# A change to a kernel

A Trainium2 kernel in Tile for eight cores. Each change is traced through the code before it is run; then its result is given, and at the end why.

## The inputs

From the reference program:

~~~python
kernel_name = 'mk_decoder_postln_d1_seqx_r4_f38077'
~~~

The reference program's inputs, by name, type and shape, before any split over the cores:

~~~text
x: bfloat16 [1, 2048, 256]
ctx_768: bfloat16 [1, 1601, 192]
L0_attn_Wr: bfloat16 [1024, 256]
L0_attn_br: bfloat16 [1024]
L0_attn_Wk: bfloat16 [1024, 256]
L0_attn_bk: bfloat16 [1024]
L0_attn_Wv: bfloat16 [1024, 256]
L0_attn_bv: bfloat16 [1024]
L0_attn_Wo: bfloat16 [256, 1024]
L0_attn_bo: bfloat16 [256]
L0_attn_time_decay: bfloat16 [1024]
L0_attn_U: bfloat16 [1024]
L0_xattn_ln1_g: bfloat16 [256]
L0_xattn_ln1_b: bfloat16 [256]
L0_xattn_ln2_g: bfloat16 [192]
L0_xattn_ln2_b: bfloat16 [192]
L0_xattn_Wq: bfloat16 [256, 256]
L0_xattn_bq: bfloat16 [256]
L0_xattn_Wk: bfloat16 [192, 256]
L0_xattn_bk: bfloat16 [256]
L0_xattn_Wv: bfloat16 [192, 256]
L0_xattn_bv: bfloat16 [256]
L0_xattn_Wo: bfloat16 [256, 256]
L0_xattn_bo: bfloat16 [256]
L0_ffn_w1: bfloat16 [1024, 256]
L0_ffn_conv_w: bfloat16 [1024, 1, 3]
L0_ffn_conv_b: bfloat16 [1024]
L0_ffn_w2: bfloat16 [256, 1024]
~~~

## The kernel

This version passes the check below.

~~~python
import math
import concourse.tile as tile
from concourse import bass, mybir
from concourse.masks import make_identity
AF = mybir.ActivationFunctionType
ALU = mybir.AluOpType
AX = mybir.AxisListType
F32 = mybir.dt.float32
BF = mybir.dt.bfloat16
F16 = mybir.dt.float16
CORES = ("core_a", "core_b", "hbm")
EPS = 1e-5
_E = math.exp(-1.0 / 12.0)
EPS_R = _E / 2.0
EPS_K = _E + 0.3 * 1.0 / 11.0
EPS_V = _E
E_LO = math.exp(-20.0)
E_HI = math.exp(10.0)
RND = 1536.0
def input_shard_spec():
    return {
        "L0_ffn_w1": (CORES, None),
        "L0_ffn_conv_w": (CORES, None, None),
        "L0_ffn_w2": (None, CORES),
    }
def kernel(tc, ins, outs):
    nc = tc.nc
    G = [list(range(8))]
    v, a, g, pe, sp = nc.vector, nc.scalar, nc.gpsimd, nc.tensor, nc.sync
    x_in = ins["x"][0]
    ctx = ins["ctx_768"][0]
    S = 1601
    ET = mybir.EngineType
    with tc.sbuf_pool(name="sb", bufs=1) as sb, tc.psum_pool(name="ps", bufs=8) as psp, tc.manual_schedule(
        engines={ET.PE, ET.DVE, ET.Activation, ET.SP, ET.Pool}
    ):
        def st(shape, dt, name):
            return sb.tile(shape, dt, name=name)
        def bank(shape, dt=F32):
            return psp.tile(shape, dt, name="b", tag="b")
        why = "pid < 8, and the factor (pid < 6) keeps the rows inside the context"
        pid_a = a.partition_id()
        x_nat = st([128, 2, 256], BF, "x_nat")
        x_ext = st([86, 3, 256], BF, "x_ext")
        xs = (pid_a > 0) * (pid_a * 256 - 1 - (pid_a > 6))
        xs = nc.s_assert_within(xs, 0, 2048 - 258, skip_runtime_bounds_check_because="pid < 8")
        a.dma_start(out=x_ext[:], in_=x_in[bass.ds(xs, 258), :].rearrange("(i p) c -> p i c", p=86))
        rows = st([64, 1024], BF, "rows")
        brr = st([128, 1024], BF, "brr")
        v.memset(rows[:], 0.0)
        ones = st([128, 512], BF, "ones")
        v.memset(ones[:], 1.0)
        v.memset(brr[:], 0.0)
        row = lambda n: ins[n][:].unsqueeze(0)
        a.preload_act_table_set("exp_and_others")
        a.dma_start(out=x_nat[:], in_=x_in[bass.ds(pid_a * 256, 256), :].rearrange("(i p) c -> p i c", p=128))
        wkT = st([128, 2, 1024], BF, "wkT")
        wvT = st([128, 2, 1024], BF, "wvT")
        wrT = st([128, 2, 1024], BF, "wrT")
        woT = st([128, 8, 256], BF, "woT")
        wq = st([128, 2, 256], BF, "wq")
        wqT = st([128, 2, 256], BF, "wqT")
        wkxT = st([128, 2, 256], BF, "wkxT")
        wvxT = st([128, 2, 192], BF, "wvxT")
        wvx = st([128, 2, 256], BF, "wvx")
        wox = st([128, 2, 256], BF, "wox")
        sp.dma_start(out=rows[0:64:32, :], in_=row("L0_attn_bk").to_broadcast([2, 1024]))
        sp.dma_start_transpose(out=wkT[:], in_=ins["L0_attn_Wk"][:, :])
        sp.dma_start_transpose(out=wvT[:], in_=ins["L0_attn_Wv"][:, :])
        sp.dma_start_transpose(out=wrT[:], in_=ins["L0_attn_Wr"][:, :])
        sp.dma_start_transpose(out=woT[:], in_=ins["L0_attn_Wo"][:, :])
        wkx = st([96, 2, 256], BF, "wkx")
        sp.dma_start(out=wq[:], in_=ins["L0_xattn_Wq"][:, :].rearrange("(c p) n -> p c n", p=128))
        sp.dma_start(out=wkx[:], in_=ins["L0_xattn_Wk"][:, :].rearrange("(c p) n -> p c n", p=96))
        sp.dma_start(out=wvx[:, 0, :], in_=ins["L0_xattn_Wv"][0:128, :])
        sp.dma_start(out=wvx[0:64, 1, :], in_=ins["L0_xattn_Wv"][128:192, :])
        sp.dma_start(out=wox[:], in_=ins["L0_xattn_Wo"][:, :].rearrange("(c p) n -> p c n", p=128))
        idb = st([128, 128], BF, "idb")
        make_identity(nc, idb[:])
        ioi = st([64, 256], mybir.dt.int32, "ioi")
        g.iota(ioi[:], pattern=[[1, 256]], base=-255, channel_multiplier=0)
        iop = st([64, 1], mybir.dt.int32, "iop")
        g.iota(iop[:], pattern=[[1, 1]], base=0, channel_multiplier=1)
        g.dma_start(out=rows[2:64:32, :], in_=row("L0_attn_time_decay").to_broadcast([2, 1024]))
        g.dma_start(out=rows[3:64:32, :], in_=row("L0_attn_time_decay").to_broadcast([2, 1024]))
        g.dma_start(out=rows[4:64:32, :], in_=row("L0_attn_bv").to_broadcast([2, 1024]))
        g.dma_start(out=rows[1:64:32, :], in_=row("L0_attn_U").to_broadcast([2, 1024]))
        pid_g = g.partition_id()
        c_nat = st([128, 2, 192], BF, "c_nat")
        def crows(full, last):
            val = (pid_g < 6) * (pid_g * 256 + (full - last)) + last
            return nc.s_assert_within(val, 0, last, skip_runtime_bounds_check_because=why)
        vecB = st([12, 128], BF, "vecB")
        col = lambda n, lo, k: ins[n][lo : lo + k * 128].rearrange("(r c) -> r c", c=128)
        g.dma_start(out=c_nat[0:65, 0, :], in_=ctx[bass.ds(crows(0, 1536), 65), :])
        g.dma_start(out=c_nat[65:128, 0, :], in_=ctx[bass.ds(crows(65, 1538), 63), :])
        g.dma_start(out=c_nat[:, 1, :], in_=ctx[bass.ds(crows(128, 1473), 128), :])
        w1s = st([128, 256], BF, "w1s")
        w2s = st([128, 2, 128], BF, "w2s")
        cws = st([128, 3], BF, "cws")
        g.dma_start(out=w1s[:], in_=ins["L0_ffn_w1"][:, :])
        g.dma_start(out=w2s[:], in_=ins["L0_ffn_w2"][:, :].rearrange("(c p) h -> p c h", p=128))
        g.dma_start(out=brr[0:1, :], in_=row("L0_attn_br"))
        g.dma_start(out=cws[:], in_=ins["L0_ffn_conv_w"][:, :, :].rearrange("h o k -> h (o k)"))
        dup = lambda n: ins[n][128:192].unsqueeze(0).to_broadcast([2, 64])
        g.dma_start(out=vecB[0:2, :], in_=col("L0_xattn_ln1_g", 0, 2))
        g.dma_start(out=vecB[2:4, :], in_=col("L0_xattn_ln1_b", 0, 2))
        g.dma_start(out=vecB[4:6, :], in_=col("L0_xattn_bq", 0, 2))
        g.dma_start(out=vecB[6:8, :], in_=col("L0_xattn_bv", 0, 2))
        sp.dma_start(out=vecB[8:9, :], in_=col("L0_xattn_ln2_g", 0, 1))
        sp.dma_start(out=vecB[9:10, :].rearrange("o (r c) -> o r c", r=2), in_=dup("L0_xattn_ln2_g").unsqueeze(0))
        sp.dma_start(out=vecB[10:11, :], in_=col("L0_xattn_ln2_b", 0, 1))
        sp.dma_start(out=vecB[11:12, :].rearrange("o (r c) -> o r c", r=2), in_=dup("L0_xattn_ln2_b").unsqueeze(0))
        brow = st([1, 1536], BF, "brow")
        sp.dma_start(out=brow[:, 0:256], in_=row("L0_attn_bo"))
        sp.dma_start(out=brow[:, 256:512], in_=row("L0_xattn_bo"))
        sp.dma_start(out=brow[:, 512:1536], in_=row("L0_ffn_conv_b"))
        scratch = bank([128, 512])
        def spin(n, w=376):
            for _ in range(n):
                pe.matmul(scratch[:, 72 : 72 + w], lhsT=ones[:, 0:128], rhs=ones[:, 0:w], start=True, stop=True)
        spin(7)
        idh = st([128, 128], F16, "idh")
        v.tensor_copy(idh[:], idb[:])
        ones32 = st([128, 128], F32, "ones32")
        v.memset(ones32[:], 1.0)
        neghalf = st([128, 2], F32, "neghalf")
        v.memset(neghalf[:], -0.5)
        pid_v = v.partition_id()
        tab = st([128, 16], F32, "tab")
        v.memset(tab[:, 0:8], 1.0)
        v.memset(tab[:, 8:16], 0.0)
        wvo = st([128, 2, 256], BF, "wvo")
        bvo = st([128, 256], BF, "bvo")
        v.memset(wvo[64:128, 1, :], 0.0)
        v.memset(bvo[:], 0.0)
        vp = st([128, 2, 257], BF, "vp")
        v.memset(vp[:, :, 256:257], 1.0)
        hp = st([128, 10, 4], BF, "hp")
        v.memset(hp[:], 0.0)
        mask = st([128, 8], F32, "mask")
        v.tensor_copy(mask[:], tab[:, bass.ds(8 - pid_v, 8)])
        kc = st([64, 1], F32, "kc")
        k8 = st([64, 8], F32, "k8")
        v.tensor_scalar(iop[:], iop[:], 31, None, op0=ALU.bitwise_and)
        v.tensor_reduce(k8[:, 5:6], mask[0:64, :], axis=AX.X, op=ALU.add)
        v.tensor_copy(kc[:], iop[:])
        v.tensor_scalar(k8[:, 5:6], k8[:, 5:6], 256.0, -1792.0, op0=ALU.mult, op1=ALU.add)
        v.tensor_scalar(k8[:, 0:1], kc[:], 2.0, None, op0=ALU.is_lt)
        v.tensor_scalar(k8[:, 1:2], kc[:], 1.0, -1.0, op0=ALU.is_equal, op1=ALU.mult)
        v.tensor_scalar(k8[:, 2:3], kc[:], 2.0, k8[:, 5:6], op0=ALU.is_equal, op1=ALU.mult)
        v.tensor_scalar(k8[:, 3:4], kc[:], 3.0, None, op0=ALU.is_equal)
        lk = st([64, 128], BF, "lk")
        lw = st([64, 256], BF, "lw")
        lv = st([64, 128], BF, "lv")
        v.tensor_scalar(k8[:, 7:8], kc[:], 4.0, None, op0=ALU.is_equal)
        v.tensor_tensor(k8[:, 6:7], k8[:, 0:1], k8[:, 7:8], op=ALU.add)
        v.tensor_scalar(k8[:, 6:7], k8[:, 6:7], -3.0e38, None, op0=ALU.mult)
        v.tensor_tensor(k8[:, 4:5], k8[:, 1:2], k8[:, 2:3], op=ALU.add)
        v.tensor_scalar(lk[:], ones[0:64, 0:128], k8[:, 0:1], None, op0=ALU.mult)
        v.tensor_scalar(lv[:], ones[0:64, 0:128], k8[:, 7:8], None, op0=ALU.mult)
        xT = st([128, 2, 260], BF, "xT")
        v.memset(xT[:, :, 0:260:259], 0.0)
        xo = nc.s_assert_within(pid_v * 0 + 1 + (pid_v > 6) - (pid_v < 1), 0, 2, skip_runtime_bounds_check_because="pid < 8")
        pxt = bank([128, 2, 512], BF)
        for c in range(2):
            for i in range(3):
                pe.transpose(pxt[:, c, i * 86 : (i + 1) * 86], x_ext[:, i, c * 128 : (c + 1) * 128], idb[0:86, 0:86])
        spin(4)
        v.tensor_copy(xT[:, :, 1:259], pxt[:, :, 0:258])
        xd = st([128, 2, 256], BF, "xd")
        xk = st([128, 2, 256], BF, "xk")
        xv = st([128, 2, 256], BF, "xv")
        xr = st([128, 2, 256], BF, "xr")
        def interp(o, e, lo, hi):
            v.scalar_tensor_tensor(o[:, :, lo:hi], xd[:, :, lo:hi], float(e), xT[:, :, bass.ds(xo + (2 + lo), hi - lo)], op0=ALU.mult, op1=ALU.add)
        v.tensor_tensor(xd[:], xT[:, :, bass.ds(xo, 256)], xT[:, :, bass.ds(xo + 2, 256)], op=ALU.subtract)
        interp(xk, EPS_K, 0, 128)
        v.tensor_scalar(rows[:], rows[:], k8[:, 6:7], None, op0=ALU.max)
        interp(xk, EPS_K, 128, 256)
        interp(xv, EPS_V, 0, 128)
        v.tensor_scalar(lw[:], ioi[:], k8[:, 3:4], k8[:, 4:5], op0=ALU.mult, op1=ALU.add)
        interp(xv, EPS_V, 128, 256)
        eu = st([128, 2, 1024], BF, "eu")
        ee = st([128, 2, 1024], BF, "ee")
        vv = st([128, 2, 1024], BF, "vv")
        ev = st([128, 2, 1024], BF, "ev")
        euv = st([128, 2, 1024], BF, "euv")
        bsl = [slice(0, 512), slice(512, 1024)]
        tsl = [slice(0, 128), slice(128, 256)]
        zk, zv = {}, {}
        def k_mm(i):
            for b in range(2):
                zk[i, b] = bank([128, 512])
                for c in range(2):
                    pe.matmul(zk[i, b][:], lhsT=xk[:, c, tsl[i]], rhs=wkT[:, c, bsl[b]], start=(c == 0), stop=False)
            for b in range(2):
                r = slice(32 * b, 32 * b + 5)
                pe.matmul(zk[i, b][:], lhsT=lk[r, :], rhs=rows[r, bsl[b]], start=False, stop=True)
        def w_mm(i):
            for b in range(2):
                r = slice(32 * b, 32 * b + 5)
                pe.matmul(zk[i, b][:], lhsT=lw[r, tsl[i]], rhs=rows[r, bsl[b]], start=False, stop=True, skip_group_check=True)
        def v_mm(i):
            for b in range(2):
                zv[i, b] = bank([128, 512])
                for c in range(2):
                    pe.matmul(zv[i, b][:], lhsT=xv[:, c, tsl[i]], rhs=wvT[:, c, bsl[b]], start=(c == 0), stop=False)
            for b in range(2):
                r = slice(32 * b, 32 * b + 5)
                pe.matmul(zv[i, b][:], lhsT=lv[r, :], rhs=rows[r, bsl[b]], start=False, stop=True)
        def clip(t, i):
            v.tensor_scalar(t[:, i, :], t[:, i, :], E_HI, E_LO, op0=ALU.min, op1=ALU.max)
        cst = st([128, 2, 6], F32, "cst")
        cmv = st([128, 2, 2], F32, "cmv")
        cve = st([128, 2], F32, "cve")
        crs = st([128, 2], F32, "crs")
        tots = st([128, 18], F32, "tots")
        k_mm(0)
        for b in range(2):
            a.activation(eu[:, 0, bsl[b]], zk[0, b][:], AF.Exp)
        k_mm(1)
        for b in range(2):
            a.activation(eu[:, 1, bsl[b]], zk[1, b][:], AF.Exp)
        v_mm(0)
        for i in range(2):
            v.bn_stats(cst[:, i, :], c_nat[:, i, :])
        for i in range(2):
            v.bn_aggr(cmv[:, i, :], cst[:, i, :])
        clip(eu, 0)
        v.tensor_scalar(cve[:], cmv[:, :, 1], EPS, None, op0=ALU.add)
        g.tensor_tensor(crs[:], cve[:], neghalf[:], op=ALU.pow)
        tri = st([128, 256], BF, "tri")
        g.memset(tri[:], 1.0)
        g.affine_select(
            out=tri[:], in_=tri[:], pattern=[[1, 256]], compare_op=ALU.is_gt, fill=0.0, base=0, channel_multiplier=-1
        )
        w_mm(0)
        w_mm(1)
        a.copy(vv[:, 0, bsl[0]], zv[0, 0][:])
        v_mm(1)
        for i in range(2):
            for b in range(2):
                a.activation(ee[:, i, bsl[b]], zk[i, b][:], AF.Exp)
        a.copy(vv[:, 1, bsl[0]], zv[1, 0][:])
        interp(xr, EPS_R, 0, 256)
        clip(eu, 1)
        v.tensor_copy(vv[:, 0, bsl[1]], zv[0, 1][:])
        xc = st([128, 2, 256], BF, "xc")
        for i in range(2):
            v.tensor_scalar(xc[:, i, 0:192], c_nat[:, i, :], cmv[:, i, 0:1], crs[:, i : i + 1], op0=ALU.subtract, op1=ALU.mult)
        v.tensor_copy(xc[:, :, 192:256], xc[:, :, 128:192])
        v.tensor_reduce(tots[:, 16:17], w1s[:], axis=AX.X, op=ALU.add, apply_absolute_value=True)
        v.tensor_reduce(tots[:, 17:18], w2s[:].rearrange("p c h -> p (c h)"), axis=AX.X, op=ALU.add, apply_absolute_value=True)
        g.tensor_tensor(euv[:, 0, :], eu[:, 0, :], vv[:, 0, :], op=ALU.mult)
        clip(ee, 0)
        v.tensor_tensor(ev[:, 0, :], ee[:, 0, :], vv[:, 0, :], op=ALU.mult)
        v.tensor_copy(vv[:, 1, bsl[1]], zv[1, 1][:])
        clip(ee, 1)
        v.tensor_tensor(ev[:, 1, :], ee[:, 1, :], vv[:, 1, :], op=ALU.mult)
        sig = st([128, 8, 256], BF, "sig")
        ptot = scratch[:, 464:480]
        def totals(q, src):
            for j in range(8):
                for i in range(2):
                    pe.matmul(
                        ptot[:, q * 8 + j : q * 8 + j + 1], lhsT=src[:, i, j * 128 : (j + 1) * 128], rhs=ones[:, 0:1],
                        start=(i == 0), stop=(i == 1),
                    )
        for j in range(0, 8, 2):
            if j == 6:
                totals(1, ee)
                totals(0, ev)
            z = bank([128, 2, 256])
            for h in range(2):
                js = slice((j + h) * 128, (j + h + 1) * 128)
                for c in range(2):
                    pe.matmul(z[:, h, :], lhsT=wrT[:, c, js], rhs=xr[:, c, :], start=(c == 0), stop=False)
                pe.matmul(z[:, h, :], lhsT=brr[:, js], rhs=ones[:, 0:256], start=False, stop=True)
            a.activation(sig[:, j : j + 2, :], z[:], AF.Tanh, scale=0.5)
        tot_all = st([128, 8, 18], F32, "tot_all")
        ctxT_all = st([128, 8, 512], BF, "ctxT_all")
        vp_all = st([128, 8, 514], BF, "vp_all")
        w1_all = st([128, 8, 768], BF, "w1_all")
        w2_all = st([128, 8, 256], BF, "w2_all")
        hl_all = st([128, 8, 4], BF, "hl_all")
        fin_all = [st([128, 8, 256], BF, "fin_all%d" % i) for i in range(2)]
        v.tensor_copy(tots[:, 0:16], ptot)
        pct = bank([128, 2, 256], BF)
        for i in range(2):
            for c in range(2):
                pe.transpose(pct[:, c, i * 128 : (i + 1) * 128], xc[:, i, c * 128 : (c + 1) * 128], idb[:])
        a.preload_act_table_set("natural_log_exp_and_others")
        with tc.collective(
            replica_groups=G,
            shared_outs=[tot_all[:], ctxT_all[:], vp_all[:], w1_all[:], w2_all[:], hl_all[:], fin_all[0][:], fin_all[1][:]],
            sems=8,
        ) as cc:
            def allgather(dst, src, k):
                inc = cc.remote_dma_broadcast_einops(dst[:], src, remote_sem=cc.sems[k], repeat="R p f -> S p R f")
                cc.wait_inc(cc.sems[k], inc, acquire=[dst[:]])
            allgather(tot_all, tots[:], 0)
            ab = []
            def ab_mm(j):
                js = slice(j * 128, (j + 1) * 128)
                t = bank([128, 2, 256])
                ab.append(t)
                for q, s1, s2 in ((1, ee, eu), (0, ev, euv)):
                    pe.matmul(t[:, q, :], lhsT=s1[:, 0, js], rhs=tri[:], start=True, stop=False)
                    pe.matmul(t[:, q, 128:256], lhsT=s1[:, 1, js], rhs=tri[:, 0:128], start=False, stop=False)
                    pe.matmul(t[:, q, 0:128], lhsT=s2[:, 0, js], rhs=idb[:], start=False, stop=False)
                    pe.matmul(t[:, q, 128:256], lhsT=s2[:, 1, js], rhs=idb[:], start=False, stop=True)
            cols = st([128, 12], F32, "cols")
            colb = st([128, 12], BF, "colb")
            ctxT = st([128, 2, 256], BF, "ctxT")
            tv = st([128, 4], BF, "tv")
            mw = st([128, 2, 256], BF, "mw")
            g2s = st([128, 2], F32, "g2s")
            us = st([128, 2], F32, "us")
            tmp = st([128, 16, 8], F32, "tmp")
            base = st([128, 16], F32, "base")
            wsum = st([128, 2], F32, "wsum")
            G1, B1, BQ, BV, G2, B2 = 0, 2, 4, 6, 8, 10
            v.tensor_tensor(euv[:, 1, :], eu[:, 1, :], vv[:, 1, :], op=ALU.mult)
            v.tensor_copy(ctxT[:], pct[:])
            allgather(ctxT_all, ctxT[:].rearrange("p c k -> p (c k)"), 1)
            ab_mm(0)
            ab_mm(1)
            for j in range(2, 8):
                ab_mm(j)
            v.tensor_tensor(
                tmp[:], tot_all[:, :, 0:16].rearrange("p r f -> p f r"), mask[:].unsqueeze(1).to_broadcast([128, 16, 8]), op=ALU.mult
            )
            v.tensor_reduce(base[:], tmp[:], axis=AX.X, op=ALU.add)
            v.tensor_reduce(wsum[:], tot_all[:, :, 16:18].rearrange("p r f -> p f r"), axis=AX.X, op=ALU.add)
            v.tensor_scalar(
                sig[:].rearrange("p j t -> p (j t)"), sig[:].rearrange("p j t -> p (j t)"), 0.5, 0.5, op0=ALU.mult, op1=ALU.add
            )
            lnB = st([128, 8, 256], F32, "lnB")
            rB = st([128, 8, 256], BF, "rB")
            rs = st([128, 8, 256], BF, "rs")
            P = st([128, 8, 256], BF, "P")
            def wo_mm(j):
                for i in range(2):
                    pe.matmul(
                        po[:, i, :], lhsT=P[:, j, tsl[i]], rhs=woT[:, j, :], start=False, stop=(j == 7), skip_group_check=True
                    )
            def ln_b(h):
                a.activation(lnB[:, h, :], ab[h][:, 1, :], AF.Ln, bias=base[:, 8 + h : 9 + h], scale=1.0)
            def exp_b(j):
                a.activation(rB[:, j : j + 2, :], lnB[:, j : j + 2, :], AF.Exp, scale=-1.0)
            def p_calc(j):
                v.tensor_tensor(rs[:, j : j + 2, :], rB[:, j : j + 2, :], sig[:, j : j + 2, :], op=ALU.mult)
                for h in (j, j + 1):
                    v.scalar_tensor_tensor(P[:, h, :], ab[h][:, 0, :], base[:, h : h + 1], rs[:, h, :], op0=ALU.add, op1=ALU.mult)
            pt = scratch[:, 452:456]
            pu = scratch[:, 456:458]
            pws = scratch[:, 450:452]
            wm = st([128, 2], F32, "wm")
            wi = st([128, 2], F32, "wi")
            pcb = scratch[:, 488:500].bitcast(BF)[:, 0:12]
            pe.transpose(pcb, vecB[:], idb[0:12, 0:12])
            po = bank([128, 2, 256])
            for i in range(2):
                pe.matmul(po[:, i, :], lhsT=ones[0:1, 0:128], rhs=brow[:, 0:256], start=(i == 0), stop=False, skip_group_check=True)
            for h in range(8):
                ln_b(h)
                if h > 0 and h % 2 == 0:
                    exp_b(h - 2)
                    p_calc(h - 2)
            exp_b(6)
            wo_mm(0)
            wo_mm(1)
            pwv = bank([128, 2, 192], BF)
            for e in range(2):
                es_ = slice(e * 128, (e + 1) * 128)
                for c in range(2):
                    pe.transpose(pwv[:, e, c * 128 : c * 128 + (128, 64)[c]], wvx[0 : (128, 64)[c], c, es_], idb[0 : (128, 64)[c], 0 : (128, 64)[c]])
            wo_mm(2)
            wo_mm(3)
            v.tensor_copy(cols[:], pcb)
            v.tensor_copy(colb[:], pcb)
            pwk = bank([128, 2, 192], BF)
            pwq = bank([128, 2, 256], BF)
            for e in range(2):
                es_ = slice(e * 128, (e + 1) * 128)
                for c in range(2):
                    pe.transpose(pwk[:, e, c * 96 : (c + 1) * 96], wkx[:, c, es_], idb[0:96, 0:96])
            wo_mm(4)
            wo_mm(5)
            for e in range(2):
                es_ = slice(e * 128, (e + 1) * 128)
                for c in range(2):
                    pe.transpose(pwq[:, e, c * 128 : (c + 1) * 128], wq[:, c, es_], idb[:])
            for e in range(2):
                for c in range(2):
                    pe.matmul(pt[:, e : e + 1], lhsT=wq[:, c, e * 128 : (e + 1) * 128], rhs=colb[:, B1 + c : B1 + c + 1], start=(c == 0), stop=(c == 1))
                pe.matmul(pt[:, 2 + e : 3 + e], lhsT=wvx[:, 0, e * 128 : (e + 1) * 128], rhs=colb[:, B2 : B2 + 1], start=True, stop=False)
                pe.matmul(pt[:, 2 + e : 3 + e], lhsT=wvx[0:64, 1, e * 128 : (e + 1) * 128], rhs=colb[0:64, B2 + 1 : B2 + 2], start=False, stop=True)
            pe.matmul(pws, lhsT=ones32[:], rhs=wsum[:], start=True, stop=True)
            a.copy(wvxT[:], pwv[:])
            a.copy(wkxT[:, :, 0:192], pwk[:])
            a.copy(wkxT[:, :, 192:256], pwk[:, :, 128:192])
            a.copy(wqT[:], pwq[:])
            p_calc(6)
            v.tensor_tensor(tv[:], pt, cols[:, BQ : BQ + 4], op=ALU.add)
            v.tensor_scalar(wm[:], pws, 1.0 / 262144.0, 1e-5, op0=ALU.mult, op1=ALU.max)
            v.reciprocal(wi[:], wm[:])
            v.tensor_scalar(g2s[:], cols[:, G2 : G2 + 2], 1.0 / 16.0, None, op0=ALU.mult)
            wo_mm(6)
            wo_mm(7)
            for c in range(2):
                for e in range(2):
                    pe.matmul(pu[:, c : c + 1], lhsT=wkxT[:, e, c * 128 : (c + 1) * 128], rhs=tv[:, e : e + 1], start=(e == 0), stop=(e == 1))
            pm = bank([128, 2, 256])
            for c in range(2):
                for e in range(2):
                    pe.matmul(pm[:, c, :], lhsT=wqT[:, e, c * 128 : (c + 1) * 128], rhs=wkxT[:, e, :], start=(e == 0), stop=(e == 1))
            pw = bank([128, 2, 256])
            for e in range(2):
                pe.matmul(pw[:, 0, :], lhsT=wvxT[:, e, 0:128], rhs=wox[:, e, :], start=(e == 0), stop=(e == 1))
            for e in range(2):
                pe.matmul(pw[0:64, 1, :], lhsT=wvxT[:, e, 128:192], rhs=wox[:, e, :], start=(e == 0), stop=(e == 1))
            pbv = bank([1, 256])
            for e in range(2):
                pe.matmul(pbv[:], lhsT=tv[:, 2 + e : 3 + e], rhs=wox[:, e, :], start=(e == 0), stop=False)
            pe.matmul(pbv[:], lhsT=ones[0:1, 0:1], rhs=brow[:, 256:512], start=False, stop=True)
            for c in range(2):
                a.activation(mw[:, c, :], pm[:, c, :], AF.Identity, scale=cols[:, G1 + c : G1 + c + 1])
            a.activation(wvo[:, 0, :], pw[:, 0, :], AF.Identity, scale=cols[:, G2 : G2 + 1])
            a.activation(wvo[0:64, 1, :], pw[0:64, 1, :], AF.Identity, scale=cols[0:64, G2 + 1 : G2 + 2])
            a.copy(bvo[0:1, :], pbv[:])
            def vp_mm(i):
                pe.matmul(pvp[:, i, :], lhsT=ctxT[:, 0, tsl[i]], rhs=wvo[:, 0, :], start=True, stop=False)
                pe.matmul(pvp[:, i, :], lhsT=ctxT[:, 1, tsl[i]], rhs=wvo[:, 1, :], start=False, stop=False)
                pe.matmul(pvp[:, i, :], lhsT=ones[:, 0:128], rhs=bvo[:], start=False, stop=True)
            def stats(r, name):
                s6 = st([128, 6], F32, name + "s6")
                mv = st([128, 2], F32, name + "mv")
                v.bn_stats(s6[:], r)
                v.bn_aggr(mv[:], s6[:])
                return mv
            wir = st([1, 128], BF, "wir")
            x1 = st([128, 2, 256], F32, "x1")
            x1hT = [st([128, 2, 128], BF, "x1hT%d" % i) for i in range(2)]
            r1 = [st([128, 256], F32, "r1_%d" % i) for i in range(2)]
            mv1, rst1x, rst1 = [], [], []
            x1h = [st([128, 256], BF, "x1h_%d" % i) for i in range(2)]
            qT = [[st([128, 128], BF, "qT%d%d" % (i, c)) for c in range(2)] for i in range(2)]
            q1 = st([128, 256], F16, "q1")
            cwf = st([128, 3], F32, "cwf")
            q1t = st([128, 3, 256], BF, "q1t")
            vv2 = [st([128, 2], F32, "vv2_%d" % i) for i in range(2)]
            for i in range(2):
                rst1x.append(st([128, 1], F32, "rst1x%d" % i))
                rst1.append(st([128, 1], F32, "rst1%d" % i))
                v.tensor_tensor(r1[i][:], po[:, i, :], x_nat[:, i, :], op=ALU.add)
                mv1.append(stats(r1[i][:], "l1_%d" % i))
                v.tensor_scalar(vv2[i][:, 1:2], mv1[i][:, 1:2], 1.0 + EPS, EPS * EPS, op0=ALU.mult, op1=ALU.add)
                g.tensor_tensor(rst1x[i][:], vv2[i][:, 1:2], neghalf[:, 0:1], op=ALU.pow)
            v.tensor_tensor(us[:], pu, g2s[:], op=ALU.mult)
            v.tensor_scalar(q1[:], w1s[:], wi[:, 0:1], RND, op0=ALU.mult, op1=ALU.add)
            v.tensor_scalar(x1h[0][:], r1[0][:], mv1[0][:, 0:1], rst1x[0][:], op0=ALU.subtract, op1=ALU.mult)
            v.tensor_scalar(q1[:], q1[:], RND - 1.0, RND + 1.0, op0=ALU.max, op1=ALU.min)
            v.tensor_copy(cwf[:], cws[:])
            v.tensor_scalar(wir[:], ones[0:1, 0:128], wi[0:1, 0:1], None, op0=ALU.mult)
            v.tensor_scalar(x1h[1][:], r1[1][:], mv1[1][:, 0:1], rst1x[1][:], op0=ALU.subtract, op1=ALU.mult)
            px1, pq = {}, {}
            def x1_t(i):
                px1[i] = bank([128, 2, 128], BF)
                for c in range(2):
                    pe.transpose(px1[i][:, c, :], x1h[i][:, c * 128 : (c + 1) * 128], idb[:])
                a.copy(x1hT[i][:], px1[i][:])
            def q_mm(i):
                for c2 in range(2):
                    pq[i, c2] = bank([128, 128])
                    for c in range(2):
                        pe.matmul(pq[i, c2][:], lhsT=mw[:, c, c2 * 128 : (c2 + 1) * 128], rhs=x1hT[i][:, c, :], start=(c == 0), stop=(c == 1))
                v.tensor_scalar(qT[i][0][:], pq[i, 0][:], g2s[:, 0:1], us[:, 0:1], op0=ALU.mult, op1=ALU.add)
                a.activation(qT[i][1][:], pq[i, 1][:], AF.Identity, scale=g2s[:, 1:2], bias=us[:, 1:2])
            spin(4)
            x1_t(0)
            pvp = bank([128, 2, 256])
            vp_mm(0)
            q_mm(0)
            vp_mm(1)
            x1_t(1)
            q_mm(1)
            a.copy(vp[:, :, 0:256], pvp[:])
            allgather(vp_all, vp[:].rearrange("p i n -> p (i n)"), 2)
            for k in range(3):
                v.tensor_scalar(q1t[:, k, :], q1[:], RND, cwf[:, k : k + 1], op0=ALU.subtract, op1=ALU.mult)
            pq1 = bank([128, 6, 128], BF)
            for k in range(3):
                for c in range(2):
                    pe.transpose(pq1[:, k * 2 + c, :], q1t[:, k, c * 128 : (c + 1) * 128], idb[:])
            w1t = st([128, 768], BF, "w1t")
            a.copy(w1t[:], pq1[:].rearrange("p k h -> p (k h)"))
            allgather(w1_all, w1t[:], 3)
            for i in range(2):
                v.tensor_scalar(vv2[i][:, 0:1], mv1[i][:, 1:2], EPS, None, op0=ALU.add)
                g.tensor_tensor(rst1[i][:], vv2[i][:, 0:1], neghalf[:, 0:1], op=ALU.pow)
            for i in range(2):
                g.tensor_scalar(x1[:, i, :], r1[i][:], mv1[i][:, 0:1], rst1[i][:], op0=ALU.subtract, op1=ALU.mult)
            q2 = st([128, 2, 128], F16, "q2")
            q2b = st([128, 2, 128], BF, "q2b")
            g.tensor_scalar(q2[:], w2s[:], wi[:, 1:2], RND, op0=ALU.mult, op1=ALU.add)
            g.tensor_scalar(q2[:], q2[:], RND - 1.0, RND + 1.0, op0=ALU.max, op1=ALU.min)
            g.tensor_scalar(q2b[:], q2[:], RND, None, op0=ALU.subtract)
            NCH = [512, 512, 512, S - 1536]
            NK = 13
            pT = st([128, NK, 256], BF, "pT")
            es = [st([128, 1664], BF, "es%d" % i) for i in range(2)]
            mx4 = [st([128, 4], F32, "mx4_%d" % i) for i in range(2)]
            nm = [st([128, 1], F32, "nm_%d" % i) for i in range(2)]
            tail = bank([128, 512])
            scs = [[None] * 4, [None] * 4]
            def score(i):
                def c0(n):
                    w = NCH[n]
                    if n < 3:
                        scs[i][n] = bank([128, 512])[:]
                        pe.matmul(
                            scs[i][n].rearrange("p (s k) -> p s k", s=2), lhsT=qT[i][0][:],
                            rhs=ctxT_all[:, 2 * n : 2 * n + 2, 0:256], start=True, stop=False,
                        )
                    else:
                        scs[i][n] = (tail if i == 0 else scratch)[:, 0:w]
                        pe.matmul(scs[i][n], lhsT=qT[i][0][:], rhs=ctxT_all[:, 6, 0:w], start=True, stop=False)
                def c1(n):
                    w = NCH[n]
                    h = slice(64 * (n % 2), 64 * (n % 2) + 64)
                    if n < 3:
                        pe.matmul(
                            scs[i][n].rearrange("p (s k) -> p s k", s=2), lhsT=qT[i][1][h, :],
                            rhs=ctxT_all[h, 2 * n : 2 * n + 2, 256:512], start=False, stop=True,
                        )
                    else:
                        pe.matmul(scs[i][n], lhsT=qT[i][1][h, :], rhs=ctxT_all[h, 6, 256 : 256 + w], start=False, stop=True)
                if i == 0:
                    order = ((c0, 0), (c1, 0), (c0, 1), (c1, 1), (c0, 2), (c0, 3), (c1, 2), (c1, 3))
                else:
                    order = ((c0, 3), (c1, 3), (c0, 0), (c0, 1), (c1, 0), (c1, 1), (c0, 2), (c1, 2))
                for f, n in order:
                    f(n)
            def smax(i):
                for n in ((0, 1, 2, 3), (3, 0, 1, 2))[i]:
                    v.reduce_max(mx4[i][:, n : n + 1], scs[i][n], axis=AX.X)
                v.tensor_reduce(nm[i][:], mx4[i][:], axis=AX.X, op=ALU.max, negate=True)
            def sexp(i):
                for n in range(4):
                    a.activation(es[i][:, n * 512 : n * 512 + NCH[n]], scs[i][n], AF.Exp, bias=nm[i][:], scale=1.0)
            score(0)
            smax(0)
            sexp(0)
            score(1)
            smax(1)
            pa = [None, None]
            pps = {}
            def trans(i, k4):
                ks = range(4 * k4, min(4 * k4 + 4, NK))
                pp = pps[i, k4] = bank([128, 4, 128], BF)
                for k in ks:
                    w = 128 if k < 12 else S - 1536
                    pe.transpose(pp[0:w, k - 4 * k4, :], es[i][:, k * 128 : k * 128 + w], idb[:])
            def pcopy(i, k4, f=v.tensor_copy):
                if k4 < 3:
                    f(pT[:, 4 * k4 : 4 * k4 + 4, tsl[i]], pps[i, k4][:])
                else:
                    f(pT[0 : S - 1536, 12, tsl[i]], pps[i, k4][0 : S - 1536, 0, :])
            def av(i, k4):
                if k4 == 0:
                    pa[i] = bank([128, 512])
                for k in range(4 * k4, min(4 * k4 + 4, NK)):
                    w = 128 if k < 12 else S - 1536
                    pe.matmul(
                        pa[i][:, 0:257], lhsT=pT[0:w, k, tsl[i]], rhs=vp_all[0:w, k // 2, (k % 2) * 257 : (k % 2) * 257 + 257],
                        start=(k == 0), stop=(k == NK - 1),
                    )
            xdq = [st([128, 256], BF, "xdq%d" % i) for i in range(2)]
            dd = [st([128, 256], F32, "dd%d" % i) for i in range(2)]
            rst2 = [st([128, 1], F32, "rst2_%d" % i) for i in range(2)]
            mxa = [st([128, 1], F32, "mxa%d" % i) for i in range(2)]
            def ln2a(i):
                rsum = st([128, 1], F32, "rsum%d" % i)
                r2 = st([128, 256], F32, "r2_%d" % i)
                s6 = st([128, 6], F32, "l2s6%d" % i)
                mv = st([128, 2], F32, "l2mv%d" % i)
                ve = st([128, 1], F32, "ve2_%d" % i)
                v.reciprocal(rsum[:], pa[i][:, 256:257])
                yield
                v.scalar_tensor_tensor(r2[:], pa[i][:, 0:256], rsum[:], x1[:, i, :], op0=ALU.mult, op1=ALU.add)
                yield
                v.bn_stats(s6[:], r2[:])
                yield
                v.bn_aggr(mv[:], s6[:])
                yield
                v.tensor_scalar(ve[:], mv[:, 1:2], EPS, None, op0=ALU.add)
                g.tensor_tensor(rst2[i][:], ve[:], neghalf[:, 0:1], op=ALU.pow)
                v.tensor_scalar(dd[i][:], r2[:], mv[:, 0:1], None, op0=ALU.subtract)
                yield
                v.tensor_reduce(mxa[i][:], dd[i][:], axis=AX.X, op=ALU.max, apply_absolute_value=True)
                yield
            def ln2b(i):
                m5 = st([128, 1], F32, "m5%d" % i)
                dq = st([128, 1], F32, "dq%d" % i)
                sc_ = st([128, 1], F32, "sq%d" % i)
                sr = st([128, 1], F32, "sr%d" % i)
                xq = st([128, 256], F16, "xq%d" % i)
                v.tensor_scalar(m5[:], mxa[i][:], rst2[i][:], 1e-5, op0=ALU.mult, op1=ALU.max)
                yield
                v.reciprocal(sc_[:], m5[:])
                v.tensor_scalar(dq[:], m5[:], 1.0 / 127.0, None, op0=ALU.mult)
                yield
                v.tensor_scalar(sr[:], sc_[:], 127.0, rst2[i][:], op0=ALU.mult, op1=ALU.mult)
                yield
                v.tensor_scalar(xq[:], dd[i][:], sr[:], RND, op0=ALU.mult, op1=ALU.add)
                yield
                v.tensor_scalar(xdq[i][:], xq[:], RND, dq[:], op0=ALU.subtract, op1=ALU.mult)
                yield
            def run(*gens):
                gens = list(gens)
                while gens:
                    for t in list(gens):
                        if next(t, StopIteration) is StopIteration:
                            gens.remove(t)
            for k4 in range(4):
                trans(0, k4)
            pcopy(0, 0, a.copy)
            sexp(1)
            a.preload_act_table_set("silu_and_others")
            for k4 in range(1, 4):
                pcopy(0, k4)
            av(0, 0)
            av(0, 1)
            trans(1, 0)
            pcopy(1, 0)
            av(0, 2)
            av(0, 3)
            trans(1, 1)
            pcopy(1, 1)
            av(1, 0)
            trans(1, 2)
            pcopy(1, 2, a.copy)
            trans(1, 3)
            pcopy(1, 3, a.copy)
            av(1, 1)
            run(ln2a(0))
            av(1, 2)
            av(1, 3)
            pq2 = bank([128, 2, 128], BF)
            for c in range(2):
                pe.transpose(pq2[:, c, :], q2b[:, c, :], idb[:])
            w2t = st([128, 256], BF, "w2t")
            a.copy(w2t[:], pq2[:].rearrange("p c h -> p (c h)"))
            allgather(w2_all, w2t[:], 4)
            w1v = w1_all[:].rearrange("p r (k h) -> p r k h", k=6)
            hb = [[bank([128, 512]) for _ in range(2)] for _ in range(2)]
            x2 = st([128, 2, 256], F32, "x2")
            x2T = st([128, 2, 258], BF, "x2T")
            hls = st([128, 4], BF, "hls")
            phl = scratch[:, 460:464]
            def tap(i, k, last, bs=(0, 1)):
                for b in bs:
                    for c in range(2):
                        pe.matmul(
                            hb[i][b][:].rearrange("p (r h) -> p r h", r=4), lhsT=x2T[:, c, i * 128 + k : i * 128 + k + 128],
                            rhs=w1v[:, 4 * b : 4 * b + 4, k * 2 + c, :], start=False, stop=(last and c == 1),
                        )
            for i in range(2):
                for b in range(2):
                    pe.matmul(hb[i][b][:], lhsT=wir[:], rhs=brow[:, 512 + 512 * b : 1024 + 512 * b], start=True, stop=False)
            def x2t(i):
                px = bank([128, 2, 128], BF)
                for c in range(2):
                    pe.transpose(px[:, c, :], xdq[i][:, c * 128 : (c + 1) * 128], idb[:])
                for c in range(2):
                    pe.matmul(phl[:, 2 * c + i : 2 * c + i + 1], lhsT=xdq[i][:, c * 128 : (c + 1) * 128], rhs=idb[:, 127 * i : 127 * i + 1], start=True, stop=True)
                a.copy(x2T[:, :, 1 + i * 128 : 129 + i * 128], px[:])
            spin(9)
            run(ln2a(1), ln2b(0))
            x2t(0)
            run(ln2b(1))
            tap(0, 1, False)
            x2t(1)
            v.tensor_copy(hls[:], phl)
            allgather(hl_all, hls[:], 5)
            for i in range(2):
                g.tensor_scalar(x2[:, i, :], dd[i][:], rst2[i][:], None, op0=ALU.mult)
            v.tensor_copy(hp[:, 1:9, :], hl_all[:])
            v.tensor_copy(x2T[:, :, 0:1], hp[:, bass.ds(pid_v, 1), :].rearrange("p s (c k) -> p (s c) k", c=2)[:, :, 1:2])
            v.tensor_copy(x2T[:, :, 257:258], hp[:, bass.ds(pid_v + 2, 1), :].rearrange("p s (c k) -> p (s c) k", c=2)[:, :, 0:1])
            tap(0, 2, False)
            tap(1, 1, False)
            tap(0, 0, True)
            for b in range(2):
                tap(1, 0, False, (b,))
                tap(1, 2, True, (b,))
            hs = [st([128, 1024], BF, "hs%d" % i) for i in range(2)]
            hq = [st([128, 1024], F16, "hq%d" % i) for i in range(2)]
            hqT = [st([128, 8, 128], BF, "hqT%d" % i) for i in range(2)]
            dqm = [st([128, 1], F32, "dqm%d" % i) for i in range(2)]
            mh = [st([128, 2], F32, "mh%d" % i) for i in range(2)]
            sch = [st([128, 1], F32, "sqh%d" % i) for i in range(2)]
            dqh = [st([128, 1], F32, "dqh%d" % i) for i in range(2)]
            mh1 = [st([128, 1], F32, "mh1%d" % i) for i in range(2)]
            def silu(i):
                for b in range(2):
                    a.activation(hs[i][:, bsl[b]], hb[i][b][:], AF.Silu, scale=wm[:, 0:1])
            def hmax(i, b):
                v.tensor_reduce(mh[i][:, b : b + 1], hs[i][:, bsl[b]], axis=AX.X, op=ALU.max, apply_absolute_value=True)
            def hscale(i):
                v.tensor_scalar(mh1[i][:], mh[i][:, 0:1], mh[i][:, 1:2], 1e-5, op0=ALU.max, op1=ALU.max)
                v.tensor_scalar(dqh[i][:], mh1[i][:], 1.0 / 127.0, None, op0=ALU.mult)
                v.reciprocal(sch[i][:], dqh[i][:])
            def hquant(i, b, f=v):
                if f is v:
                    v.tensor_scalar(hq[i][:, bsl[b]], hs[i][:, bsl[b]], sch[i][:], RND, op0=ALU.mult, op1=ALU.add)
                else:
                    a.activation(hq[i][:, bsl[b]], hs[i][:, bsl[b]], AF.Copy, scale=sch[i][:], bias=RND)
            ph, pf = {}, {}
            def ht(i):
                for b in range(2):
                    ph[i, b] = bank([128, 4, 128], F16)
                    for r in range(4):
                        pe.transpose(ph[i, b][:, r, :], hq[i][:, (4 * b + r) * 128 : (4 * b + r + 1) * 128], idh[:])
            def hcopy(i):
                v.tensor_scalar(hqT[i][:, 0:4, :], ph[i, 0][:], RND, None, op0=ALU.subtract)
                a.activation(hqT[i][:, 4:8, :], ph[i, 1][:], AF.Copy, bias=-RND)
            def w2_mm(i, rs=range(8)):
                if 0 in rs:
                    pf[i] = bank([128, 256])
                for r in rs:
                    pe.matmul(pf[i][:], lhsT=hqT[i][:, r, :], rhs=w2_all[:, r, :], start=(r == 0), stop=(r == 7))
            o = outs[0][0].rearrange("(r a p) c -> a p r c", p=128, a=2)
            def ln3(i):
                r3 = st([128, 256], F32, "r3_%d" % i)
                v.scalar_tensor_tensor(r3[:], pf[i][:], dqm[i][:], x2[:, i, :], op0=ALU.mult, op1=ALU.add)
                yield
                s6 = st([128, 6], F32, "l3s6%d" % i)
                mv = st([128, 2], F32, "l3mv%d" % i)
                v.bn_stats(s6[:], r3[:])
                yield
                v.bn_aggr(mv[:], s6[:])
                yield
                ve = st([128, 1], F32, "ve3_%d" % i)
                rst = st([128, 1], F32, "rst3_%d" % i)
                v.tensor_scalar(ve[:], mv[:, 1:2], EPS, None, op0=ALU.add)
                g.tensor_tensor(rst[:], ve[:], neghalf[:, 0:1], op=ALU.pow)
                yield
                fo = st([128, 256], BF, "fo%d" % i)
                v.tensor_scalar(fo[:], r3[:], mv[:, 0:1], rst[:], op0=ALU.subtract, op1=ALU.mult)
                allgather(fin_all[i], fo[:], 6 + i)
                sp.dma_start(out=o[i], in_=fin_all[i][:])
                yield
            silu(0)
            hmax(0, 0)
            hmax(0, 1)
            silu(1)
            hscale(0)
            hmax(1, 0)
            for b in range(2):
                hquant(0, b, a)
            hmax(1, 1)
            hscale(1)
            for b in range(2):
                hquant(1, b)
            for i in range(2):
                v.tensor_tensor(dqm[i][:], dqh[i][:], wm[:, 1:2], op=ALU.mult)
            ht(0)
            for b in range(2):
                a.activation(hqT[0][:, 4 * b : 4 * b + 4, :], ph[0, b][:], AF.Copy, bias=-RND)
            w2_mm(0, range(4))
            ht(1)
            hcopy(1)
            w2_mm(0, range(4, 8))
            w2_mm(1)
            t = [ln3(0), ln3(1)]
            for i in range(2):
                for _ in range(4):
                    next(t[i])
            run(*t)
~~~

## The check

Each version is built for the chip and then run in the instruction-level simulator with its race detector on. The run must end, and the outputs must be finite and agree with the reference within bounds. A version can fail by a data race, a semaphore race, a deadlock, NaN or inf, wrong values, a read of memory that it has not written, or a refusal by the build. The simulator fills memory that was never written with NaN and refuses most reads of bytes that still belong to an earlier tile. Tile gives a tile its slot at its first write; tiles of one tag take their slots in the order in which the code first writes them, while other ready work may be reordered; a deadlock over slots is found when the kernel is built.

## Change 1, to the kernel above

~~~diff
--- before.py
+++ after.py
@@ -2,6 +2,7 @@
 import concourse.tile as tile
 from concourse import bass, mybir
 from concourse.masks import make_identity
+from concourse.replica_groups import get_cc_xor_peer_info
 AF = mybir.ActivationFunctionType
 ALU = mybir.AluOpType
 AX = mybir.AxisListType
@@ -299,6 +300,18 @@
             def allgather(dst, src, k):
                 inc = cc.remote_dma_broadcast_einops(dst[:], src, remote_sem=cc.sems[k], repeat="R p f -> S p R f")
                 cc.wait_inc(cc.sems[k], inc, acquire=[dst[:]])
+            def peer(arm, rank):
+                return get_cc_xor_peer_info(arm.logical - arm.logical % 8 + rank, rank, node_id_4=arm.node_id_4)
+            def gather0(dst, src, k, o):
+                for arm in tc.SwitchCoreId([ET.Pool, ET.SP]):
+                    rank = arm.logical % 8
+                    p = peer(arm, rank)
+                    cc.remote_dma(
+                        dst[:, rank, :], src, remote_sem=cc.sems[k], pid=p.peer_pid, routing_id=p.peer_routing_id, dma_engine_mask=p.peer_dma_mask
+                    )
+                    if rank == 0:
+                        cc.wait_inc(cc.sems[k], sum(bin(peer(arm, r).peer_dma_mask).count("1") for r in range(8)), acquire=[dst[:]])
+                        sp.dma_start(out=o, in_=dst[:])
             allgather(tot_all, tots[:], 0)
             ab = []
             def ab_mm(j):
@@ -750,8 +763,7 @@
                 yield
                 fo = st([128, 256], BF, "fo%d" % i)
                 v.tensor_scalar(fo[:], r3[:], mv[:, 0:1], rst[:], op0=ALU.subtract, op1=ALU.mult)
-                allgather(fin_all[i], fo[:], 6 + i)
-                sp.dma_start(out=o[i], in_=fin_all[i][:])
+                gather0(fin_all[i], fo[:], 6 + i, o[i])
                 yield
             silu(0)
             hmax(0, 0)
~~~

### Trace

**Step 1. The hunks.**
- Hunk 1 imports `get_cc_xor_peer_info`. It touches no buffer.
- Hunk 2 adds `peer` and `gather0` beside `allgather`. They touch `dst` slices `dst[:, rank, :]`, `cc.sems[k]`, Pool and SP (through `tc.SwitchCoreId([ET.Pool, ET.SP])`), and the output view `o`.
- Hunk 3, in `ln3`, replaces `allgather(fin_all[i], fo[:], 6 + i)` and the SP store of `fin_all[i]` by `gather0(fin_all[i], fo[:], 6 + i, o[i])`. The buffers are `fin_all[0..1]`, `fo0`, `fo1` and semaphores 6 and 7. No PSUM bank, pool tag or tile allocation changes.

**Step 2. Names and shapes.** `ET` is bound at the top of `kernel` as `mybir.EngineType`, before `gather0` runs. `o` inside `gather0` is a parameter, so the outer `o` does not interfere. `fo` is `[128, 256]` BF. `fin_all[i]` is `[128, 8, 256]` BF, so `dst[:, rank, :]` is `[128, 256]`, starting at byte rank × 512 of each partition: 0 for rank 0, 1536 for rank 3, 3584 for rank 7, ending at 4096. The eight slices tile the buffer exactly, without overlap. `o[i]` is `p r c` with r = 8, matching `[128, 8, 256]`. The shapes agree.

**Step 3. Does each sender address core 0?** `peer(arm, rank)` passes base + rank as the core and `rank` as the xor distance. Taking the name at its word:
- Rank 0: 0 xor 0 = 0, a send to itself.
- Rank 3: 3 xor 3 = 0.
- Rank 7: 7 xor 7 = 0.

All eight arms therefore target core 0 of the group of eight. The slice index is the sender's rank, so core 0 receives r = 0..7 in rank order. The rows of x were loaded at `pid_a * 256`, and `o` is `(r a p) c` with a = 2 and p = 128, so rank r owns rows 256r onward. The placement is right. The body of `get_cc_xor_peer_info` is left out, so its argument order rests on the name.

**Step 4. Does the wait count match the increments?** In arm 0 the wait is for the sum over r of the set bits of `peer(arm, r).peer_dma_mask`. The masks are recomputed from arm 0's base and `node_id_4`, for cores 0..7, with xor r. Sender r computes `peer(its arm, r)`. Its base is the same, because `arm.logical - arm.logical % 8` is shared by the group, and its node is the same. So the counted mask is the one each sender passes as `dma_engine_mask`.

The sum is then right if each engine in the mask adds one. The Trainium skill (DMA page) says each participating engine posts a strongly ordered +1 after its own data, which supports counting engines. It also says that on HWDGE a sequencer fills up the remaining 16 − k, which would make each sender 16. Whether `remote_dma` fills up in that way is in code left out. An engine-mask argument together with a bit count is consistent with one increment per selected engine. Nothing printed contradicts it.

**Step 5. Can the wait pass early?** Semaphores 6 and 7 are each used by one gather only: i = 0 uses 6 and i = 1 uses 7. Indices 0..5 belong to the other gathers, and `sems=8` covers all of them. The eight senders of semaphore 6 all contribute to one total, and the wait is for that whole total. No intermediate value releases it, so the partial-count hazard of two transfers sharing a semaphore does not arise. A late sender for k = 6 cannot be covered by an early one for k = 7.

**Step 6. Can it hang?** `t` holds two generators. Each gets four `next` calls: `r3`, `bn_stats`, `bn_aggr`, and `ve` with the Pool `pow`. The `pow` of i = 1 is therefore issued on Pool before either switch. `run(*t)` then issues `fo0`, switch 0, `fo1`, switch 1.

`fo0` and `fo1` are DVE work, and DVE is not in `[ET.Pool, ET.SP]`. In switch 0, core 0 sends its slice first and only then waits. Cores 1..7 send and leave. No sender waits for core 0, so core 0's wait depends on seven cores that depend only on the earlier gathers. Those still run everywhere: semaphores 0..5 are untouched. In switch 1 core 0 sends again after its wait on 6, and no other core needs that send. No cycle closes.

**Step 7. Is the store ordered after arrival?** `cc.wait_inc(..., acquire=[dst[:]])` precedes `sp.dma_start(out=o, in_=dst[:])` in the same arm. The acquire names the whole buffer, and the store reads the whole buffer. The old form had the same two statements in the same order. The remote slices are written by other cores, and the acquire orders them before the read. Core 0's own slice is in the count too, through r = 0.

**Step 8. Is any buffer overwritten early?** `fin_all[0]` and `fin_all[1]` are distinct tiles in `bufs=1` with their own names, used for nothing else. Both are listed in `shared_outs`. `fo0` and `fo1` have no later writer. Two sends into different slices do not meet. On cores 1..7 `fin_all` stays unwritten and nothing there reads it: the store sits under `if rank == 0`.

**Step 9. What of the output on cores 1..7?** Before the change every core stored the full `o`. Now only rank 0 does, and `outs[0]` on the other seven is never written. If the comparison reads each core's copy, it finds NaN there. If it reads one full copy from the first core, nothing is lost. The kernel has an input sharding function and none for outputs, and every core formerly wrote an identical full result, so one copy holds everything. Which copy is compared is not in the printed lines. This suspicion stays open as the largest doubt.

**Step 10. Crossbar transposes next to remote writes.** The hang page of the Trainium skill warns of DMA transposes in flight with remote writes. The only transposing DMAs are the four weight loads at the start. Their results feed `k_mm`, `v_mm`, the `z` matmuls and `wo_mm`, all long before `fo`. They are finished here.

**Step 11. Operand legality.** The source and destination of the remote sends are SBUF and both BF, so there is no cast. PSUM is not involved. The SP store is a plain HWDGE copy whose outer dimension is 128. Whether the switch is accepted inside `manual_schedule` is left out; both of its engines are in that set.

**Step 12. Weighing.** Peer, slice, count and order agree on the printed lines, and no wait lacks its sender. The riskiest new access is core 0's store reading seven remote slices, closed by the `wait_inc` with `acquire=[dst[:]]`. Ranked doubts: the unwritten outputs of cores 1..7 (NaN), then the increment per engine (hang), then a refusal of the switch. The forecast is a pass, with moderate confidence.

Verdict before the run: it passes the check (chance of passing: 57 in 100).

### Result

The version passed the check.

## Why change 1 passed

A near version read memory that it had not written, or went out of bounds:

~~~text
concourse.bass_interp.WorkerFailure: Worker process crashed during simulation: 2 (exit code 1), 3 (exit code 1), 4 (exit code 1), 5 (exit code 1), 6 (exit code 1), 7 (exit code 1), 8 (exit code 1)
Worker 2 raised RuntimeError: Attempt to read data for sbuf tensor fin_all0_400 (id: 69) accessed memory that's uninitialized
(The other workers' errors are in this exception's `raised`, and on stderr.)
~~~

From that version to this one:

~~~diff
--- before.py
+++ after.py
@@ -303,6 +303,6 @@
             def peer(arm, rank):
                 return get_cc_xor_peer_info(arm.logical - arm.logical % 8 + rank, rank, node_id_4=arm.node_id_4)
-            def gather0(dst, src, k):
-                for arm in tc.SwitchCoreId([ET.Pool]):
+            def gather0(dst, src, k, o):
+                for arm in tc.SwitchCoreId([ET.Pool, ET.SP]):
                     rank = arm.logical % 8
                     p = peer(arm, rank)
@@ -312,4 +312,5 @@
                     if rank == 0:
                         cc.wait_inc(cc.sems[k], sum(bin(peer(arm, r).peer_dma_mask).count("1") for r in range(8)), acquire=[dst[:]])
+                        sp.dma_start(out=o, in_=dst[:])
             allgather(tot_all, tots[:], 0)
             ab = []
@@ -763,6 +764,5 @@
                 fo = st([128, 256], BF, "fo%d" % i)
                 v.tensor_scalar(fo[:], r3[:], mv[:, 0:1], rst[:], op0=ALU.subtract, op1=ALU.mult)
-                gather0(fin_all[i], fo[:], 6 + i)
-                sp.dma_start(out=o[i], in_=fin_all[i][:])
+                gather0(fin_all[i], fo[:], 6 + i, o[i])
                 yield
             silu(0)
~~~

It holds because the store stands inside the arm of the only core whose buffer is filled. All eight senders push to core 0, so `fin_all0` and `fin_all1` stay unwritten on ranks 1 to 7.

The near version sent the same slices but kept `sp.dma_start(out=o[i], in_=fin_all[i][:])` after the switch, where every core ran it. Its run stopped in workers 2 to 8, and worker 2 read "fin_all0_400", "memory that's uninitialized". Worker 1 is not listed; it is likely rank 0, the only core with data.

That the near run read instead of hanging fits a settled rule: the join pads the other arms up to the largest announced count, so on ranks 1 to 7 the read was not held for ever, yet no bytes had come.

Now `sp.dma_start(out=o, in_=dst[:])` sits under `if rank == 0:`, and `ET.SP` joins the switch. On core 0 the deciding rule is that `cc.wait_inc`, called as here, executes nothing, but later reads of the buffers in `acquire=[dst[:]]` wait for the count. The store reads exactly that buffer, and the count sums the mask bits of all eight senders, slice `rank` from each.

The checker's rule on unwritten memory comes from the message and the check text. The pass also shows that the check does not need the outputs of the other seven cores.

On a chip. No chip run of this version is shown, and a pass in the simulator leaves that open.

The trace in hindsight. The forecast was right. Step 8 decided it: "nothing there reads it: the store sits under `if rank == 0`", exactly what the near version lacked.

Step 6 is false in "core 0 sends its slice first and only then waits" and "core 0 sends again after its wait on 6": `cc.wait_inc`, called as here, executes nothing and holds no engine, so the store, a later access of `dst`, waits for the count, and not Pool's next send. Its conclusion of no cycle stands.

Steps 3 and 4 rested on left-out code: the helper's arguments, and one increment per mask bit. The pass supports both in the simulator. Step 9's doubt is settled for this check: seven unwritten copies do no harm. Step 11's doubt is settled too, since the build accepts the switch.

The last step named the acquire as the closing line; `if rank == 0:` matters equally.

To carry over. When a broadcast to all cores becomes a gather to one, check that each later read of the gathered buffer runs only on the receiving core, and that its declared count and acquire cover that read there.
